# A change to a kernel

A Trainium2 kernel in raw Bass. Each change is traced through the code before it is run; then its result is given, and at the end why.

## The inputs

The reference program's inputs, by name, type and shape:

~~~text
L0_attn_x: float32 [16, 256, 128]
L0_attn_W: float32 [128, 384]
L0_ffn_router_w: float32 [8, 128]
L0_ffn_rg: float32 [8, 128, 512]
L0_ffn_ru: float32 [8, 128, 512]
L0_ffn_rd: float32 [8, 512, 128]
L0_ffn_sg: float32 [128, 1024]
L0_ffn_su: float32 [128, 1024]
L0_ffn_sd: float32 [1024, 128]
L1_attn_in_proj_weight: float32 [384, 128]
L1_attn_in_proj_bias: float32 [384]
L1_attn_out_proj_weight: float32 [128, 128]
L1_attn_out_proj_bias: float32 [128]
L1_ffn_w_red: float32 [128, 16]
L1_ffn_wg: float32 [8, 16]
L1_ffn_w1: float32 [8, 128, 512]
L1_ffn_b1: float32 [8, 512]
L1_ffn_w2: float32 [8, 512, 128]
L1_ffn_b2: float32 [8, 128]
~~~

## The kernel

This version passes the check below. Parts that the changes do not touch are left out, as marked.

~~~python
from contextlib import ExitStack
import numpy as np
import concourse.bass as bass
import concourse.mybir as mybir
F32 = mybir.dt.float32
BF16 = mybir.dt.bfloat16
I32 = mybir.dt.int32
U32 = mybir.dt.uint32
ALU = mybir.AluOpType
ACT = mybir.ActivationFunctionType
AX = mybir.AxisListType.X
P = 128
BATCH, SEQ, D = 16, 256, 128
T = BATCH * SEQ
NT = T // P
QT = SEQ // P
LN_EPS = 1e-5
# ... lines 18 to 24 left out
GT = 4
NG = NT // GT
BIG = 3e38
NH, HD = 16, 8
# ... lines 29 to 37 left out
FULL = 4
CLAMPED = 9
# ... lines 40 to 46 stand in the diff
NO_TOKEN = 1 << 20
W_ALL = 2 * I1 + I1 // P + D
EXP_LAG = 25
COMBINE_0, COMBINE_1, STATS, VARIANCE, NORM, TURN, HT, QKV, QK_COPY, VALUES = -41, -40, -39, -38, -33, -30, -29, -26, -25, -19
SPLIT_MAX_0, SPLIT_MAX_1, TURN_MAX, COPY_MAX = NH + 1, NH + 2, NH + 4, NH + 5
# ... lines 52 to 59 stand in the diff
        bits = int(np.array(rest, np.float32).view(np.uint32))
        bits = (bits + 0x7FFF + ((bits >> 16) & 1)) & 0xFFFF0000
        part = np.array(bits, np.uint32).view(np.float32)
        parts.append(float(part))
# ... lines 64 to 67 left out
STRIP = [sum(BIAS_PARTS[:h]) for h in range(FULL)] + [sum(BIAS_PARTS[FULL:h]) for h in range(FULL, CLAMPED)]
def bias_from(h, k):
    return 0 if h < FULL else (P * k + int(MAX_BIAS / SLOPES[h]) + 1) // 2 * 2
def batch_at(slot, offset):
    c, r = divmod(slot - offset, NH)
    return c if r == 0 and 0 <= c < BATCH else None
# ... lines 74 to 76 left out
def alive(b, n):
    return not isinstance(b, int) or 0 <= b < n
def pipelined(eng, step, n, lag, peel=2, places=2, ahead=0):
    for b in range(peel):
        step(b, b % places)
    with eng.Fori(peel // places, (n - ahead) // places) as i:
        for k in range(places):
            step(places * i + k, k)
    for b in range(n - ahead, n + lag):
        step(b, b % places)
# ... lines 87 to 90 left out
def _build(nc, t, ctx):
    def sb(name, shape, dt=F32):
        return ctx.enter_context(nc.sbuf_tensor(name, shape, dt))
# ... lines 94 to 100 stand in the diff
    var = sb("var", [P, NT])
    rstd = sb("rstd", [P, NT])
    ln_tmp = sb("ln_tmp", [P, 4, NT])
    token_no = sb("token_no", [P, NT])
    minus_half = sb("minus_half", [P, NT])
# ... lines 106 to 113 left out
    rt = [sb(f"rt{k}", [P, NT, E0])[:] for k in range(6)]
    rs = [sb(f"rs{k}", [P, NT])[:] for k in range(8)]
# ... lines 116 to 124 left out
    bo = sb("bo", [P, D])
    w_redT = sb("w_redT", [GD, D])
    wgT = sb("wgT", [GD, E1])
    wg_all = sb("wg_all", [P, E1, GD])
    w_gate = sb("w_gate", [P, E1])
    inv_norm = sb("inv_norm", [P, E1])
# ... lines 131 to 138 stand in the diff
    back_row = sb("back_row", [P, E0, CT, 1], U32)
# ... lines 140 to 146 stand in the diff
        n = int(np.prod(shape[1:])) * (2 if dt == BF16 else 4) // 4
        a = arena[:, used[0]:used[0] + n]
        used[0] += n
        assert used[0] <= ARENA, used
        if dt != F32:
            a = a.bitcast(dt)
        if len(shape) > 2:
            names = "abcde"[:len(shape) - 1]
            a = a.rearrange(f"p ({' '.join(names)}) -> p {' '.join(names)}",
                            **{n: m for n, m in zip(names[1:], shape[2:])})
        return a
# ... lines 158 to 211 left out
    oTu = carve([P, NH // HG, SEQ])
    rinv3 = carve([P, QT, NH])
# ... lines 214 to 219 stand in the diff
    rel = carve([P, SEQ + P])
# ... lines 221 to 224 left out
    one_row = carve([P, SEQ], BF16)
# ... lines 226 to 236 stand in the diff
    gj = carve([P, 2, I1 // P, P])
# ... lines 238 to 243 left out
    const_done = sem("const_done")
    stats_done = sem("stats_done")
    var_done = sem("var_done")
    rstd_done = sem("rstd_done")
# ... lines 248 to 306 left out
    h3_done = sem("h3_done")
# ... lines 308 to 311 left out
    qk3_done = sem("qk3_done")
# ... lines 313 to 325 left out
    max_rows_done = sem("max_rows_done")
# ... lines 327 to 335 left out
    o3_done = sem("o3_done")
# ... lines 337 to 344 stand in the diff
    prefill5 = sem("prefill5")
    sq_done = sem("sq_done")
    norm_root = sem("norm_root")
    gate_mm = sem("gate_mm")
    gate_done = sem("gate_done")
    h5_done = sem("h5_done")
    tr5 = sem("tr5")
    h5T_done = sem("h5T_done")
    router5_mm = sem("router5_mm")
    less_done = sem("less_done")
    exp5_done = sem("exp5_done")
# ... lines 356 to 363 stand in the diff
    trj = sem("trj")
# ... lines 365 to 370 left out
    stored = [sem(f"stored{k}") for k in range(2)]
    xg_dram = nc.dram_tensor("xg_rows", (SLOTS + 2 * T, ID_ROW), F32).ap()
    back_dram = nc.dram_tensor("back_rows", (2 * T, D), F32).ap()
    sorted_dram = nc.dram_tensor("sorted_rows", (TILES * P, ROW), F32).ap()
    out_rows = t["out"].rearrange("b s d -> (b s) d")
    part_dram = nc.dram_tensor("qk_parts", (2, 2, PARTS, P, SEQ), BF16).ap()
    def wait_apart(eng, *waits):
        for s, v in waits:
            eng.wait_ge(s, v)
            eng.sem_inc(waits_met, 1)
# ... lines 381 to 386 left out
    def _(sp):
# ... lines 388 to 398 left out
        for dst, src in ((w_redT[:], t["w_redT"]), (wgT[:], t["wgT"]), (wg_all[:], t["wg"].partition_broadcast(P))):
            sp.dma_start(dst, src).then_inc(gate_in, 16)
        sp.wait_ge(empty_set, 2)
        sp.dma_start(sorted_dram.rearrange("(p n) d -> p n d", p=P),
                     empty_row[:].unsqueeze(1).to_broadcast([P, TILES, ROW])).then_inc(prefill5, 16)
        sp.dma_start(xg_dram[0:SLOTS].rearrange("(p n) d -> p n d", p=P),
                     empty_row[:, 0:ID_ROW].unsqueeze(1).to_broadcast([P, SLOTS // P, ID_ROW])).then_inc(prefill, 16)
        sp.dma_start(back_dram.rearrange("(p n) d -> p n d", p=P),
                     empty_row[:, 0:D].unsqueeze(1).to_broadcast([P, 2 * T // P, D])).then_inc(prefill, 16)
# ... lines 408 to 428 left out
        def replicate(c):
            wait_apart(sp, (parts_done, c + 1), *([(qk3_in[(c - 2) % RING], 192 * ((c - 2) // RING + 1))] if c >= 2 else []))
            sp.dma_start(part_dram[c % 2].rearrange("w a p t -> p (w a) t"), part.rearrange("p w a t -> p (w a) t")).then_inc(parts_out[c % 2], 16)
            wait_apart(sp, (parts_out[c % 2], 16 * (c // 2 + 1)), *([(st3_mm, NH * (c - RING + 1))] if c >= RING else []))
# ... lines 433 to 443 left out
        def send_max(c):
            wait_apart(sp, (max_rows_done, c + 1))
            sp.dma_start(qs[MROW:KALL, c % RING], max_rows[0:PARTS * NH, c % 2]).then_inc(max_in[c % 2], 16)
# ... lines 447 to 451 left out
        for r in range(RING):
            for dst, first, src in ((qs, LIN, q_row), (qs, LIN + PARTS, slope_rows), (ks, LIN, slope_rows),
                                    (ks, LIN + PARTS, k_row), (ks, MROW, one_row)):
                sp.dma_start(dst[first:first + PARTS, r], src[0:PARTS * NH]).then_inc(rows_in, 16)
# ... lines 456 to 466 left out
        sp.wait_ge(st3_mm, NH * BATCH)
# ... lines 468 to 471 left out
        def sorted_rows(j, p):
# ... lines 473 to 483 stand in the diff
        nc.gpsimd.memset(keep[:], 1.0).then_inc(const_zero, 1)
        nc.gpsimd.memset(minus_half[:], -0.5).then_inc(const_zero, 1)
        pool.wait_ge(const_zero, 3)
        nc.gpsimd.affine_select(out=ident[:], in_=ident[:], compare_op=ALU.not_equal, fill=1.0, base=0,
                                pattern=[[-1, P]], channel_multiplier=1).then_inc(const_done, 1)
        nc.gpsimd.affine_select(out=keep[:], in_=keep[:], compare_op=ALU.is_ge, fill=0.0, base=0,
                                pattern=[[-P, QT], [1, SEQ]], channel_multiplier=-1).then_inc(const_done, 1)
        def rsqrt(n):
            pool.wait_ge(var_done, n + 1)
            nc.gpsimd.tensor_tensor(rstd[:], var[:], minus_half[:], ALU.pow).then_inc(rstd_done, 1)
# ... lines 494 to 502 left out
        nc.gpsimd.iota(spare_slot[:], pattern=[[2 * P, NT], [1, 2]], base=SLOTS, channel_multiplier=2,
                       allow_small_or_imprecise_dtypes=True).then_inc(const_done, 1)
# ... lines 505 to 507 left out
        nc.gpsimd.memset(half[:], 0.5)
        nc.gpsimd.iota(tile_no[:], pattern=[[1, TILES], [0, E1]], base=0, channel_multiplier=0,
# ... lines 510 to 515 stand in the diff
        nc.gpsimd.memset(slope_row[:], 0.0).then_inc(slope_set, 1)
        pool.wait_ge(slope_set, 1)
        for h in range(FULL, NH):
# ... lines 519 to 521 left out
        nc.gpsimd.tensor_copy(ident_b[:], ident[:]).then_inc(slope_set, 1)
        rsqrt(1)
        pool.wait_ge(ms_done, 1)
        nc.gpsimd.tensor_tensor(r_rms, r_rms, minus_half[:], ALU.pow).then_inc(rms_done, 1)
        def keep_rows(g, p):
# ... lines 527 to 532 stand in the diff
                    pool.wait_ge(sent[k], 32 * i)
                nc.gpsimd.tensor_copy(send_rows[:, k, :, 0:D], xf[:, bass.ds(4 * i + k, 1), :].to_broadcast([P, 2, D]))
# ... lines 535 to 537 left out
            for k in range(4):
                for j in range(2):
                    nc.gpsimd.indirect_dma_start(out=xg_dram, out_offset=bass.IndirectOffsetOnAxis(ap=send_slot[:, k, j:j + 1], axis=0),
                                                 in_=send_rows[:, k, j, :], in_offset=None).then_inc(sent[k], 16)
# ... lines 542 to 551 left out
        def bias_strips():
            pool.wait_ge(slope_in, 16)
            strip(nc.gpsimd.iota(rel, pattern=[[1, SEQ + P]], base=-P, channel_multiplier=-1, allow_small_or_imprecise_dtypes=True))
            for h in range(CLAMPED):
                rest, rest2, n = bias_r, bias_f, BIAS_PARTS[h]
                if h < FULL:
                    parts = [strip_a[:, STRIP[h] + a, :] for a in range(n)]
                    f, r, src = bias_f, bias_r, rel
                    strip(nc.gpsimd.tensor_scalar(f, src, SLOPES[h], MAX_BIAS, ALU.mult, ALU.min))
                else:
                    parts = [strip_b[:, STRIP[h] + a, :] for a in range(n)]
# ... lines 563 to 575 left out
            nc.gpsimd.tensor_scalar(slope_rows[0:n], one_row[0:n], slope_col[:, 0:1], None, ALU.mult).then_inc(rows_set, 1)
# ... lines 577 to 593 left out
        def root(c):
            pool.wait_ge(var3_done, c + 1)
            nc.gpsimd.tensor_tensor(rstd3[:, c % 2], mv[:, c % 2, :, 2], minus_half[:, 0:QT], ALU.pow).then_inc(rstd3_done, 1)
        def parts(c):
            wait_apart(pool, (qk3_done, c + 1), *([(parts_out[(c - 1) % 2], 16 * ((c - 1) // 2 + 1))] if c >= 1 else []))
            nc.gpsimd.tensor_copy(part[:, :, 0, :], qkf).then_inc(split, 1)
            wait_apart(pool, (split, 3 * c + 1))
            nc.gpsimd.tensor_tensor(qkf, qkf, part[:, :, 0, :], ALU.subtract).then_inc(split, 1)
            wait_apart(pool, (split, 3 * c + 2))
# ... lines 603 to 627 stand in the diff
                                         in_=rj[:, p, :], in_offset=None, bounds_check=T - 1,
# ... lines 629 to 638 stand in the diff
    def eo_count(e, p):
        return 8 * CT * (e - p)
    @block.vector
    def _(dve):
        def link(ins):
            chain[0] += 1
            ins.then_inc(dve_chain, 1)
            dve.wait_ge(dve_chain, chain[0])
        def norm_stats():
            m0, m1 = stats[:, :, 1], stats[:, :, 4]
            v0, v1 = stats[:, :, 2], stats[:, :, 5]
            link(nc.vector.tensor_tensor(ln_tmp[:, 0, :], m0, m1, ALU.add))
            nc.vector.tensor_scalar(mean[:], ln_tmp[:, 0, :], 0.5, None, ALU.mult)
            link(nc.vector.tensor_tensor(ln_tmp[:, 1, :], m0, m1, ALU.subtract))
            link(nc.vector.tensor_tensor(ln_tmp[:, 2, :], ln_tmp[:, 1, :], ln_tmp[:, 1, :], ALU.mult))
            nc.vector.tensor_tensor(ln_tmp[:, 3, :], v0, v1, ALU.add)
            link(nc.vector.tensor_scalar(ln_tmp[:, 2, :], ln_tmp[:, 2, :], D / 4.0, None, ALU.mult))
            link(nc.vector.tensor_tensor(ln_tmp[:, 3, :], ln_tmp[:, 2, :], ln_tmp[:, 3, :], ALU.add))
            nc.vector.tensor_scalar(var[:], ln_tmp[:, 3, :], 1.0 / D, LN_EPS, ALU.mult,
                                    ALU.add).then_inc(var_done, 1)
# ... lines 659 to 667 left out
        dve.wait_ge(rstd_done, 1)
        dve.wait_ge(const_done, 2)
# ... lines 670 to 713 left out
        dve.wait_ge(rstd_done, 2)
# ... lines 715 to 717 left out
        nc.vector.tensor_scalar(r_rms, ln_tmp[:, 0, :], RMS_EPS, None, ALU.add).then_inc(ms_done, 1)
# ... lines 719 to 743 left out
        def ranks(out, counted):
# ... lines 745 to 747 left out
            for e in range(E0):
                last = nc.vector.tensor_tensor_scan(upto[:, :, e], ones_t[:], totals[:, :, e], 0.0, ALU.mult, ALU.add)
# ... lines 750 to 755 stand in the diff
        logits, rest, rank = rt[0], rt[1], rt[2]
        link(nc.vector.tensor_tensor(logits, bank[6][:, 0:256].rearrange("p (t e) -> p t e", e=E0),
                                     r_rms.unsqueeze(2).to_broadcast([P, NT, E0]), ALU.mult))
        first_max(logits, 0, oh[:, 0], rs[0], rs[1])
        link(nc.vector.scalar_tensor_tensor(out=rest, in0=oh[:, 0], scalar=-BIG, in1=logits, op0=ALU.mult, op1=ALU.add))
# ... lines 761 to 766 stand in the diff
        weight = rk[0]
        nc.vector.tensor_copy(weight[:, :, 0], rs[7])
        link(nc.vector.tensor_tensor(weight[:, :, 1], rs[5], rs[7], ALU.mult))
# ... lines 770 to 780 left out
        link(nc.vector.tensor_tensor(goes, goes, spare_slot[:], ALU.subtract))
        link(nc.vector.tensor_tensor(goes, goes, fits, ALU.mult))
# ... lines 783 to 788 stand in the diff
                dve.wait_ge(down_mm, free)
            nc.vector.tensor_tensor(out, sil[:, k, 0:out.shape[1]], bank[4 + k][:, 0:out.shape[1]], ALU.mult).then_inc(hid_done, 1)
        def shared(g, p):
            for c in range(8):
# ... lines 793 to 795 left out
                if c == 4 and alive(d, NG):
                    dve.wait_ge(down_mm, d + 1)
                    xs = x[:, bass.ds(GT * d, GT), :]
                    nc.vector.tensor_tensor(xs, bank[6 + q][:].rearrange("p (j d) -> p j d", d=D), xs, ALU.add).then_inc(down_read, 1)
        pipelined(dve, shared, NG, 1, 4)
        def routed(s, p):
            e, q = s - 1, 1 - p
            for k in range(8):
                if alive(e, E0):
                    c, half = k // 2, k % 2
# ... lines 806 to 844 left out
        def norm3(c):
# ... lines 846 to 851 left out
            last.then_inc(h3_done, 1)
        def values(c):
            dve.wait_ge(v3_mm, c + 1)
            if c >= RING:
                dve.wait_ge(pv3_mm, NH // HG * (c - RING + 1))
# ... lines 857 to 870 left out
        def max_parts_0(c):
            wait_apart(dve, (max3_done, NH * (c + 1)), *([(max_tr, c)] if c >= 1 else []))
# ... lines 873 to 875 left out
            nc.vector.tensor_tensor(max_rest, nm, max_part[:, :, 0, :], ALU.subtract).then_inc(max_split, 1)
        def max_parts_1(c):
# ... lines 878 to 880 left out
            nc.vector.tensor_tensor(max_part[:, :, 2, :], max_rest, max_part[:, :, 1, :], ALU.subtract).then_inc(max_parts_done, 1)
        def divide(e, u):
            sums = bank[5][:].rearrange("p (n d) -> p n d", d=TILE)
            dve.wait_ge(ob_tr, QT * e + u + 1)
            nc.vector.reciprocal(rinv3[:, u], sums[:, :, HD]).then_inc(rinv3_done, 1)
            if u == 0 and e >= 1:
                dve.wait_ge(oT3_tr, e)
            dve.wait_ge(rinv3_done, QT * e + u + 1)
# ... lines 889 to 906 stand in the diff
                row_max(n)
            if (c := batch_at(slot3, SPLIT_MAX_0)) is not None:
# ... lines 909 to 921 left out
            if (c := batch_at(slot3, VALUES)) is not None:
                values(c)
            if (c := batch_at(slot3, DIVIDE_0)) is not None:
# ... lines 925 to 966 stand in the diff
        ranks(rank, count5_mm)
        counts, first, upto = tile_rs[:, 0], tile_rs[:, 1], tile_rs[:, 2]
        link(nc.vector.tensor_scalar(counts, rt[5][:, NT - 1, :], float(P - 1), None, ALU.add))
# ... lines 970 to 972 left out
        link(nc.vector.tensor_tensor_scan(upto, ones_t[:, 0:E1], counts, 0.0, ALU.mult, ALU.add))
        link(nc.vector.tensor_tensor(first, upto, counts, ALU.subtract))
        link(nc.vector.tensor_scalar(upto, first, float(P), None, ALU.mult))
# ... lines 976 to 992 stand in the diff
            if alive(j, TILES):
                if alive(j - 4, TILES):
                    dve.wait_ge(y_done, j - 3)
                e = dve.value_load(tile_expert[0:1, bass.ds(j, 1)], min_val=0, max_val=E1 - 1)
                nc.vector.tensor_copy(w_own[:, p % 4], w_all[:, bass.ds(e, 1), :].rearrange("p a w -> p (a w)")).then_inc(own_done, 1)
# ... lines 998 to 1005 stand in the diff
                nc.vector.tensor_tensor(yj[:, q2], bank[4 + q2][:, 0:D], w_own[:, q, 2 * I1 + I1 // P:W_ALL], ALU.add).then_inc(y_done, 1)
                if alive(c - 2, TILES):
                    dve.wait_ge(stored[q2], 8 * (c - q2))
                dve.wait_ge(y_done, c + 1)
# ... lines 1010 to 1016 stand in the diff
            c = b - 2
            if alive(c, BATCH):
# ... lines 1019 to 1022 left out
                for u in range(QT):
                    last = nc.scalar.activation(probs[:, p, u, :], scores[:, p, u, :], ACT.Exp, scale=-1.0,
                                                bias=negmax[:, p, u:u + 1], accum_out=rowsum[:, p, u:u + 1])
                last.then_inc(exp_done, 1)
            if alive(b, BATCH):
# ... lines 1028 to 1030 left out
                nc.scalar.activation(hT[:, p], psum_T(p), ACT.Copy).then_inc(hT_done, 1)
            if alive(c, BATCH):
# ... lines 1033 to 1035 left out
                nc.scalar.activation(probsT[:].rearrange("p u k -> p (u k)"), bank[5][:], ACT.Copy).then_inc(pT_done, 1)
            if alive(b, BATCH):
# ... lines 1038 to 1040 left out
                nc.scalar.activation(qk[:, p].rearrange("p a k -> p (a k)"), bank[1][:], ACT.Copy).then_inc(qk_done, 1)
# ... lines 1042 to 1044 left out
                nc.scalar.activation(v[:, p].rearrange("p u d -> p (u d)"), psum_V(p), ACT.Copy).then_inc(v_done, 1)
        pipelined(act, step, BATCH, 2, 4)
        def keep_xT(g, p):
            act.wait_ge(xft_done, g + 1)
            nc.scalar.activation(xfT[:, bass.ds(GT * P * g, GT * P)], xf_tile[:, p], ACT.Copy).then_inc(xfT_done, 1)
        pipelined(act, keep_xT, NG, 0)
        act.wait_ge(d12_done, 1)
        nc.scalar.activation(rs[5], rs[4], ACT.Exp).then_inc(e2_done, 1)
# ... lines 1053 to 1061 left out
        def routed(s, p):
            if alive(s, E0):
# ... lines 1064 to 1067 left out
                nc.scalar.activation(xgT[:, p, 512:CAP], bank[1][:, 0:P], ACT.Copy).then_inc(xgT_done, 1)
# ... lines 1069 to 1078 left out
        def keep_group(g):
# ... lines 1080 to 1083 left out
            nc.scalar.activation(oTu[:, k, :], bank[4][:, 0:SEQ], ACT.Copy).then_inc(po_copied, 1)
        def turned(c):
# ... lines 1086 to 1088 left out
            nc.scalar.activation(hT3, bank[6][:, 0:SEQ], ACT.Copy).then_inc(hT3_done, 1)
        def copy_qk(c):
# ... lines 1091 to 1094 left out
            nc.scalar.activation(qkf[:, 1], bank[7][:, SEQ:2 * SEQ], ACT.Identity, bias=bqk[:, 1:2]).then_inc(qk3_done, 1)
        def copy_max(c):
# ... lines 1097 to 1099 left out
            nc.scalar.activation(max_rows[0:PARTS * NH, c % 2], bank[7][0:PARTS * NH, 0:P].bitcast(BF16), ACT.Copy).then_inc(max_rows_done, 1)
        def copy_oT(e):
            act.wait_ge(oT3_tr, e + 1)
# ... lines 1103 to 1108 stand in the diff
                exponent(n)
            n = head_at(slot3, EXP_LAG + 4)
            if n is not None and n % HG == HG - 1:
# ... lines 1112 to 1114 left out
            if (c := batch_at(slot3, QK_COPY)) is not None:
                copy_qk(c)
            if (c := batch_at(slot3, COPY_MAX)) is not None:
# ... lines 1118 to 1123 stand in the diff
            if alive(j, TILES):
                act.wait_ge(trj, j + 1)
                if alive(j - 2, TILES):
                    act.wait_ge(up_mm, j - 1)
                nc.scalar.activation(hjT[:, p % 2], bank[p % 2][:, 0:P], ACT.Copy).then_inc(hjT_done, 1)
            c, q, q2 = j - 1, (p - 1) % 4, (p - 1) % 2
            if alive(c, TILES):
                act.wait_ge(up_mm, c + 1)
                if alive(c - 2, TILES):
                    act.wait_ge(down5_mm, c - 1)
                for f in range(I1 // P):
# ... lines 1135 to 1141 stand in the diff
        pe.wait_ge(w_in, 16)
        def step(b, p):
# ... lines 1144 to 1196 left out
        def route(g, p):
# ... lines 1198 to 1205 left out
            if alive(c, NG):
                pe.wait_ge(xft_done, c + 1)
                for j in range(GT):
                    last = nc.tensor.matmul(bank[6][:, bass.ds(E0 * (GT * c + j), E0)], xf_tile[:, q, P * j:P * j + P],
# ... lines 1210 to 1215 stand in the diff
                             start=True, stop=True).then_inc(counted, 1)
        pe.wait_ge(w_shared_in, 48)
# ... lines 1218 to 1222 left out
        def shared(g, p):
            for c in range(8):
                if alive(g, NG):
                    if c == 0:
                        pe.wait_ge(xfT_done, g + 1)
                    gate_up(8 * g + c, c % 2, 512, w_sg[:, P * c:P * c + P], w_su[:, P * c:P * c + P],
# ... lines 1229 to 1234 stand in the diff
                    pe.wait_ge(hid_done, 8 * (d + 1))
# ... lines 1236 to 1245 left out
        def routed(s, p):
# ... lines 1247 to 1254 left out
            for k in range(8):
                if alive(e, E0):
                    c, half = k // 2, k % 2
# ... lines 1258 to 1274 left out
        def turn(c):
            pe.wait_ge(h3_done, c + 1)
# ... lines 1277 to 1281 left out
        def project(c):
            pe.wait_ge(hT3_done, c + 1)
            if c >= 1:
                pe.wait_ge(qk3_done, c)
                pe.wait_ge(v3_done, c)
            if c >= 3:
                pe.wait_ge(max_rows_done, c - 2)
# ... lines 1289 to 1305 left out
        def turn_max(c):
            pe.wait_ge(max_parts_done, c + 1)
# ... lines 1308 to 1313 stand in the diff
            last.then_inc(max_tr, 1)
        def score_turned(n):
            c, h = divmod(n, NH)
# ... lines 1317 to 1344 left out
            last.then_inc(pv3_mm, 1)
# ... lines 1346 to 1352 stand in the diff
                last = nc.tensor.transpose(bank[5][:, P * g:P * g + P], oTu[:, g, P * u:P * u + P], ident[:])
# ... lines 1354 to 1359 left out
        def project_out(e):
            pe.wait_ge(oT3_done, e + 1)
# ... lines 1362 to 1367 stand in the diff
                score(n)
            n = head_at(slot3, EXP_LAG)
            if n is not None:
# ... lines 1371 to 1382 left out
            if (c := batch_at(slot3, TURN_1)) is not None:
                turn_back(c, 1)
            if (c := batch_at(slot3, TURN_OUT)) is not None:
# ... lines 1386 to 1412 stand in the diff
            if alive(j, TILES):
                pe.wait_ge(hj_done, j + 1)
                if alive(j - 2, TILES):
                    pe.wait_ge(hjT_done, j - 1)
                nc.tensor.transpose(bank[p % 2][:, 0:P], hj[:, p % 2], ident[:]).then_inc(trj, 1)
# ... lines 1418 to 1428 left out
            if alive(c, TILES):
                pe.wait_ge(gelu_done, c + 1)
                if alive(c - 2, TILES):
                    pe.wait_ge(y_done, c - 1)
                for f in range(I1 // P):
# ... lines 1434 to 1440 stand in the diff
def layout(inputs):
# ... lines 1442 to 1471 left out
~~~

## The check

Each version is built for the chip and then run in the instruction-level simulator with its race detector on. The run must end, and the outputs must be finite and agree with the reference within bounds. A version can fail by a data race, a semaphore race, a deadlock, NaN or inf, wrong values, a read of memory that it has not written, or a refusal by the build. The simulator fills memory that was never written with NaN and refuses most reads of bytes that still belong to an earlier tile.

## Change 1, to the kernel above

~~~diff
--- before.py
+++ after.py
@@ -40,7 +40,7 @@
 RING = 4
 QK_SCALE = float(HD) ** -0.5
 E1, I1, GD = 8, 512, 16
-TILES = NT + E1
+TILES = NT + E1 - 1
 ROW = D + 4
 XR = 8
 ID_ROW = D + 1
@@ -52,8 +52,10 @@
 BACK = NH - 1 + EXP_LAG + 5
 TURN_0, DIVIDE_0, TURN_1, DIVIDE_1 = BACK, BACK + 1, BACK + 3, BACK + 6
 TURN_OUT, COPY_OUT, OUT = BACK + 8, BACK + 9, BACK + 11
-RESIDUAL_0, RESIDUAL_1, RESIDUAL_STATS = BACK + 14, BACK + 15, BACK + 19
-FIRST_SLOT, LAST_SLOT = COMBINE_0, NH * (BATCH - 1) + RESIDUAL_STATS + 1
+RESIDUAL, RESIDUAL_STATS, RESIDUAL_VARIANCE = BACK + 14, BACK + 15, BACK + 19
+NORM_5, TURN_5, COPY_5, ROUTER_5, LOGITS_5 = BACK + 22, BACK + 27, BACK + 28, BACK + 30, BACK + 31
+ROOT_LAG = 5
+FIRST_SLOT, LAST_SLOT = COMBINE_0, NH * (BATCH - 1) + LOGITS_5 + 1
 def bf16_parts(value):
     parts, rest = [], np.float32(value)
     for _ in range(PARTS):
@@ -94,7 +96,8 @@
     def sem(name):
         return ctx.enter_context(nc.semaphore(name))
     bank = [ctx.enter_context(nc.psum_tensor(f"bank{n}", [P, 512], F32)) for n in range(8)]
-    x = sb("x", [P, NT, D])
+    xw = sb("xw", [P, NT, ROW])
+    x = xw[:, :, 0:D]
     ident = sb("ident", [P, P])
     stats = sb("stats", [P, NT, 6])
     mean = sb("mean", [P, NT])
@@ -131,8 +134,8 @@
     half = sb("half", [P, E1])
     tile_no = sb("tile_no", [P, TILES, E1])
     empty_row = sb("empty_row", [P, ROW])
-    send5_slot = sb("send5_slot", [P, 4, 1], U32)
-    slot5 = sb("slot5", [P, NT], U32)
+    slot5 = sb("slot5", [P, NT, 1], U32)
+    lg5 = sb("lg5", [P, NT, E1])
     n_int = sb("n_int", [P, E1], I32)
     tile_expert = sb("tile_expert", [P, TILES], I32)
     token = sb("token", [P, 2, 1], U32)
@@ -140,7 +143,7 @@
     ident_b = sb("ident_b", [P, P], BF16)
     slope_row = sb("slope_row", [1, PARTS * NH])
     slope_col = sb("slope_col", [PARTS * NH, 1])
-    ARENA = 37190
+    ARENA = 37040
     arena = sb("arena", [P, ARENA])
     used = [0]
     def carve(shape, dt=F32):
@@ -214,6 +217,10 @@
     o3 = carve([P, QT, D])
     oT3 = carve([P, SEQ])
     prT3 = carve([P, 2 * HG, QT, SEQ])
+    bn5 = carve([P, 2, QT, 6])
+    mv5 = carve([P, 2, QT, 2])
+    h5 = carve([P, 2, QT, D])
+    h5T = carve([P, SEQ])
     used[0] = max(used[0], after_routed)
     strip_a = carve([P, sum(BIAS_PARTS[:FULL]), SEQ + P], BF16)
     strip_b = carve([P, sum(BIAS_PARTS[FULL:]), SEQ], BF16)
@@ -226,11 +233,7 @@
     slope_rows = carve([P, SEQ], BF16)
     used[0] = 0
     w_all = carve([P, E1, W_ALL])
-    h5 = carve([P, 2, GT, D])
-    h5T = carve([P, 2, GT * P])
     w_own = carve([P, 4, W_ALL])
-    extra = carve([P, NT, 4])
-    send5 = carve([P, 4, ROW])
     xr = carve([P, XR, ROW])
     hj = carve([P, 2, D])
     hjT = carve([P, 2, P])
@@ -337,8 +340,13 @@
     oT3_tr = sem("oT3_tr")
     oT3_done = sem("oT3_done")
     out3_mm = sem("out3_mm")
-    res3_a = sem("res3_a")
+    bo_done = sem("bo_done")
     res3_done = sem("res3_done")
+    st5_done = sem("st5_done")
+    var5_done = sem("var5_done")
+    root5_step = sem("root5_step")
+    rstd5_done = sem("rstd5_done")
+    lg5_done = sem("lg5_done")
     gate_in = sem("gate_in")
     w_all_in = sem("w_all_in")
     empty_set = sem("empty_set")
@@ -356,8 +364,7 @@
     picked5 = sem("picked5")
     count5_mm = sem("count5_mm")
     slots5_done = sem("slots5_done")
-    staged5 = sem("staged5")
-    sent5 = [sem(f"sent5{k}") for k in range(4)]
+    sent5 = sem("sent5")
     xr_in = [sem(f"xr_in{k}") for k in range(XR)]
     hj_done = sem("hj_done")
     own_done = sem("own_done")
@@ -473,11 +480,10 @@
             if alive(j - XR, TILES):
                 sp.wait_ge(rj_done, j - XR + 1)
             sp.dma_start(xr[:, p], sorted_dram[bass.ds(P * j, P)]).then_inc(xr_in[p], 16)
-        for k in range(4):
-            sp.wait_ge(sent5[k], 16 * NT // 4)
-        pipelined(sp, sorted_rows, TILES, 0, XR, XR)
+        sp.wait_ge(sent5, 16 * NT)
+        pipelined(sp, sorted_rows, TILES, 0, XR, XR - 1)
         for k in range(2):
-            sp.wait_ge(stored[k], 16 * TILES // 2)
+            sp.wait_ge(stored[k], 16 * ((TILES + 1 - k) // 2))
     @block.gpsimd
     def _(pool):
         nc.gpsimd.memset(ident[:], 0.0).then_inc(const_zero, 1)
@@ -510,6 +516,8 @@
                        allow_small_or_imprecise_dtypes=True)
         nc.gpsimd.iota(token_no[:], pattern=[[P, NT]], base=0, channel_multiplier=1,
                        allow_small_or_imprecise_dtypes=True).then_inc(const_done, 1)
+        pool.wait_ge(const_done, 4)
+        nc.gpsimd.tensor_copy(xw[:, :, D], token_no[:])
         rsqrt(0)
         nc.gpsimd.iota(alibi[:, 0, :], pattern=[[-1, SEQ + P]], base=P, channel_multiplier=1,
                        allow_small_or_imprecise_dtypes=True).then_inc(alibi_done, 1)
@@ -527,6 +535,8 @@
             wait_apart(pool, (h4_done, g + 1))
             nc.gpsimd.tensor_copy(xf[:, bass.ds(GT * g, GT), :], h4[:, p]).then_inc(xf_done, 1)
         pipelined(pool, keep_rows, NG, 0)
+        pool.wait_ge(sq_done, 1)
+        nc.gpsimd.tensor_tensor(inv_norm[:], inv_norm[:], half[:], ALU.pow).then_inc(norm_root, 1)
         def send(i):
             for k in range(4):
                 if not isinstance(i, int):
@@ -603,25 +613,32 @@
             nc.gpsimd.tensor_copy(part[:, :, 1, :], qkf).then_inc(split, 1)
             wait_apart(pool, (split, 3 * c + 3))
             nc.gpsimd.tensor_tensor(part[:, :, 2, :], qkf, part[:, :, 1, :], ALU.subtract).then_inc(parts_done, 1)
+        def output_bias(c):
+            pool.wait_ge(h3_done, c + 1)
+            xs = x[:, QT * c:QT * c + QT, :]
+            nc.gpsimd.tensor_tensor(xs, xs, bo[:].unsqueeze(1).to_broadcast([P, QT, D]), ALU.add).then_inc(bo_done, 1)
+        def root5(e):
+            shift, scale = xw[:, QT * e:QT * e + QT, D + 2], xw[:, QT * e:QT * e + QT, D + 3]
+            pool.wait_ge(var5_done, e + 1)
+            nc.gpsimd.tensor_scalar(scale, mv5[:, e % 2, :, 1], LN_EPS, None, ALU.add).then_inc(root5_step, 1)
+            nc.gpsimd.tensor_scalar(shift, mv5[:, e % 2, :, 0], -1.0, None, ALU.mult).then_inc(root5_step, 1)
+            pool.wait_ge(root5_step, 3 * e + 2)
+            nc.gpsimd.tensor_tensor(scale, scale, minus_half[:, 0:QT], ALU.pow).then_inc(root5_step, 1)
+            pool.wait_ge(root5_step, 3 * e + 3)
+            nc.gpsimd.tensor_tensor(shift, shift, scale, ALU.mult).then_inc(rstd5_done, 1)
         root(0)
-        for c in range(BATCH):
-            parts(c)
+        for c in range(BATCH + ROOT_LAG):
+            if alive(c, BATCH):
+                parts(c)
             if alive(c + 1, BATCH):
                 root(c + 1)
-        rsqrt(2)
-        pool.wait_ge(sq_done, 1)
-        nc.gpsimd.tensor_tensor(inv_norm[:], inv_norm[:], half[:], ALU.pow).then_inc(norm_root, 1)
+            if alive(c, BATCH):
+                output_bias(c)
+            if alive(c - ROOT_LAG, BATCH):
+                root5(c - ROOT_LAG)
         def send_sorted(i):
-            for k in range(4):
-                if not isinstance(i, int):
-                    pool.wait_ge(sent5[k], 16 * i)
-                nc.gpsimd.tensor_copy(send5[:, k, 0:D], x[:, 4 * i + k, :])
-                nc.gpsimd.tensor_copy(send5[:, k, D:ROW], extra[:, 4 * i + k, :])
-                nc.gpsimd.tensor_copy(send5_slot[:, k, :], slot5[:, bass.ds(4 * i + k, 1)]).then_inc(staged5, 1)
-            wait_apart(pool, (staged5, 4 * i + 4))
-            for k in range(4):
-                nc.gpsimd.indirect_dma_start(out=sorted_dram, out_offset=bass.IndirectOffsetOnAxis(ap=send5_slot[:, k, :], axis=0),
-                                             in_=send5[:, k, :], in_offset=None).then_inc(sent5[k], 16)
+            nc.gpsimd.indirect_dma_start(out=sorted_dram, out_offset=bass.IndirectOffsetOnAxis(ap=slot5[:, i, :], axis=0),
+                                         in_=xw[:, i, :], in_offset=None).then_inc(sent5, 16)
         def store(j, p):
             wait_apart(pool, (rj_done, j + 1))
             nc.gpsimd.indirect_dma_start(out=out_rows, out_offset=bass.IndirectOffsetOnAxis(ap=token[:, p, :], axis=0),
@@ -629,10 +646,9 @@
                                          oob_is_err=False).then_inc(stored[p], 16)
         pool.wait_ge(slots5_done, 1)
         pool.wait_ge(prefill5, 16)
-        send_sorted(0)
-        with pool.Fori(1, NT // 4) as i:
+        for i in range(NT):
             send_sorted(i)
-        pipelined(pool, store, TILES, 0)
+        pipelined(pool, store, TILES, 0, 2, 2, 1)
     chain = [0]
     def hidden_e(p):
         return hidden[:, p].rearrange("p c t -> p (c t)")[:, 0:I0 // P * CAP].rearrange("p (c t) -> p c t", t=CAP)
@@ -750,6 +766,9 @@
             link(last)
             link(nc.vector.tensor_tensor(out, upto, totals, ALU.subtract))
             link(nc.vector.tensor_tensor(out, out, bank[7][:, 0:256].rearrange("p (t e) -> p t e", e=E0), ALU.add))
+        dve.wait_ge(gate_in, 48)
+        link(nc.vector.tensor_tensor(wg_all[:], wg_all[:], wg_all[:], ALU.mult))
+        nc.vector.tensor_reduce(inv_norm[:], wg_all[:], AX, ALU.add).then_inc(sq_done, 1)
         dve.wait_ge(router_mm, NG)
         dve.wait_ge(rms_done, 1)
         dve.wait_ge(const_done, 3)
@@ -761,6 +780,8 @@
         first_max(rest, 1, oh[:, 1], rs[2], rs[3])
         nc.vector.tensor_tensor(rs[4], rs[3], rs[1], ALU.subtract).then_inc(d12_done, 1)
         nc.vector.tensor_tensor(picked_b, oh[:, 0], oh[:, 1], ALU.add).then_inc(picked, 1)
+        dve.wait_ge(gate_mm, 1)
+        nc.vector.tensor_copy(w_gate[:], bank[7][:, 0:E1]).then_inc(gate_done, 1)
         dve.wait_ge(e2_done, 1)
         link(nc.vector.tensor_scalar(rs[6], rs[5], 1.0, None, ALU.add))
         link(nc.vector.reciprocal(rs[7], rs[6]))
@@ -783,6 +804,10 @@
         link(nc.vector.tensor_tensor(goes, goes, spare_slot[:], ALU.add))
         nc.vector.tensor_tensor(gate_w[:], weight, fits, ALU.mult)
         nc.vector.tensor_copy(slot[:], goes).then_inc(slots_done, 1)
+        dve.wait_ge(norm_root, 1)
+        link(nc.vector.tensor_scalar(inv_norm[:], inv_norm[:], 1e-4, None, ALU.max))
+        link(nc.vector.reciprocal(inv_norm[:], inv_norm[:]))
+        nc.vector.tensor_tensor(w_gate[:], w_gate[:], inv_norm[:], ALU.mult).then_inc(gate_done, 1)
         def product(n, k, out, free):
             dve.wait_ge(sil_done, n + 1)
             if free is not None:
@@ -889,18 +914,20 @@
             nc.vector.tensor_tensor(o3[:, u].rearrange("p (h d) -> p h d", d=HD), sums[:, :, 0:HD],
                                     rinv3[:, u].unsqueeze(2).to_broadcast([P, NH, HD]), ALU.mult).then_inc(o3_done, 1)
         def residual(e):
+            dve.wait_ge(bo_done, e + 1)
             dve.wait_ge(out3_mm, e + 1)
             xs = x[:, QT * e:QT * e + QT, :]
-            nc.vector.tensor_tensor(xs, bank[5][:, 0:SEQ].rearrange("p (u d) -> p u d", d=D), xs, ALU.add).then_inc(res3_a, 1)
-        def residual_bias(e):
-            dve.wait_ge(res3_a, 2 * e + 1)
-            xs = x[:, QT * e:QT * e + QT, :]
-            nc.vector.tensor_tensor(xs, xs, bo[:].unsqueeze(1).to_broadcast([P, QT, D]), ALU.add).then_inc(res3_a, 1)
+            nc.vector.tensor_tensor(xs, bank[5][:, 0:SEQ].rearrange("p (u d) -> p u d", d=D), xs, ALU.add).then_inc(res3_done, 1)
         def residual_stats(e):
-            wait_apart(dve, (res3_a, 2 * e + 2))
-            for u in range(QT):
-                last = nc.vector.bn_stats(stats[:, 2 * e + u, :], x[:, 2 * e + u, :])
-            last.then_inc(res3_done, 1)
+            wait_apart(dve, (res3_done, e + 1))
+            for u in range(QT):
+                last = nc.vector.bn_stats(bn5[:, e % 2, u, :], x[:, QT * e + u, :])
+            last.then_inc(st5_done, 1)
+        def residual_variance(e):
+            wait_apart(dve, (st5_done, e + 1), *([(rstd5_done, e - 1)] if e >= 2 else []))
+            for u in range(QT):
+                last = nc.vector.bn_aggr(mv5[:, e % 2, u, :], bn5[:, e % 2, u, :])
+            last.then_inc(var5_done, 1)
         for slot3 in range(FIRST_SLOT, LAST_SLOT):
             n = head_at(slot3, 1)
             if n is not None:
@@ -925,42 +952,14 @@
                 divide(c, 0)
             if (c := batch_at(slot3, DIVIDE_1)) is not None:
                 divide(c, 1)
-            if (c := batch_at(slot3, RESIDUAL_0)) is not None:
+            if (c := batch_at(slot3, RESIDUAL)) is not None:
                 residual(c)
-            if (c := batch_at(slot3, RESIDUAL_1)) is not None:
-                residual_bias(c)
             if (c := batch_at(slot3, RESIDUAL_STATS)) is not None:
                 residual_stats(c)
-        dve.wait_ge(res3_done, BATCH)
-        norm_stats()
-        dve.wait_ge(gate_in, 48)
-        link(nc.vector.tensor_tensor(wg_all[:], wg_all[:], wg_all[:], ALU.mult))
-        nc.vector.tensor_reduce(inv_norm[:], wg_all[:], AX, ALU.add).then_inc(sq_done, 1)
-        dve.wait_ge(gate_mm, 1)
-        nc.vector.tensor_copy(w_gate[:], bank[7][:, 0:E1]).then_inc(gate_done, 1)
-        dve.wait_ge(norm_root, 1)
-        link(nc.vector.tensor_scalar(inv_norm[:], inv_norm[:], 1e-4, None, ALU.max))
-        link(nc.vector.reciprocal(inv_norm[:], inv_norm[:]))
-        dve.wait_ge(rstd_done, 3)
-        def norm5(g, p):
-            if alive(g, NG):
-                if alive(g - 2, NG):
-                    dve.wait_ge(tr5, g - 1)
-                for j in range(GT):
-                    last = nc.vector.tensor_scalar(h5[:, p, j, :], x[:, GT * g + j, :], mean[:, bass.ds(GT * g + j, 1)],
-                                                   rstd[:, bass.ds(GT * g + j, 1)], ALU.subtract, ALU.mult)
-                last.then_inc(h5_done, 1)
-            c, q = g - 1, 1 - p
-            if alive(c, NG):
-                dve.wait_ge(tr5, c + 1)
-                if alive(c - 2, NG):
-                    dve.wait_ge(router5_mm, c - 1)
-                nc.vector.tensor_copy(h5T[:, q, :], bank[q][:]).then_inc(h5T_done, 1)
-        pipelined(dve, norm5, NG, 1, 4)
-        dve.wait_ge(router5_mm, NG)
-        logits, less, rank = rt[0], rt[1], rt[2]
-        link(nc.vector.tensor_tensor(logits, bank[6][:, 0:256].rearrange("p (t e) -> p t e", e=E1),
-                                     inv_norm[:].unsqueeze(1).to_broadcast([P, NT, E1]), ALU.mult))
+            if (c := batch_at(slot3, RESIDUAL_VARIANCE)) is not None:
+                residual_variance(c)
+        dve.wait_ge(lg5_done, BATCH)
+        logits, less, rank = lg5[:], rt[1], rt[2]
         first_max(logits, 0, oh[:, 0], rs[0], rs[1])
         nc.vector.tensor_copy(picked_b, oh[:, 0]).then_inc(picked5, 1)
         nc.vector.tensor_tensor(less, logits, rs[1].unsqueeze(2).to_broadcast([P, NT, E1]), ALU.subtract).then_inc(less_done, 1)
@@ -976,17 +975,14 @@
         link(nc.vector.tensor_tensor(rank, rank, upto.unsqueeze(1).to_broadcast([P, NT, E1]), ALU.add))
         link(nc.vector.tensor_tensor(rank, rank, oh[:, 0], ALU.mult))
         link(nc.vector.tensor_reduce(rs[2], rank, AX, ALU.add))
-        nc.vector.tensor_copy(slot5[:], rs[2])
+        nc.vector.tensor_copy(slot5[:, :, 0], rs[2])
         tiles = tile_no[:]
         link(nc.vector.tensor_tensor(tiles, tiles, first.unsqueeze(1).to_broadcast([P, TILES, E1]), ALU.is_ge))
         link(nc.vector.tensor_reduce(owner, tiles, AX, ALU.add))
         nc.vector.tensor_scalar(tile_expert[:], owner, -1.0, None, ALU.add)
         dve.wait_ge(exp5_done, 1)
         link(nc.vector.tensor_reduce(rs[3], less, AX, ALU.add))
-        nc.vector.reciprocal(extra[:, :, 1], rs[3])
-        nc.vector.tensor_copy(extra[:, :, 0], token_no[:])
-        nc.vector.tensor_copy(extra[:, :, 2], mean[:])
-        nc.vector.tensor_copy(extra[:, :, 3], rstd[:]).then_inc(slots5_done, 1)
+        nc.vector.reciprocal(xw[:, :, D + 1], rs[3]).then_inc(slots5_done, 1)
         dve.wait_ge(w_all_in, 64)
         dve.wait_ge(slots5_done, 1)
         def tile_step(j, p):
@@ -998,8 +994,8 @@
                 dve.wait_ge(xr_in[p], 16 // XR * (j - p) + 16)
                 if alive(j - 2, TILES):
                     dve.wait_ge(trj, j - 1)
-                nc.vector.tensor_scalar(hj[:, p % 2], xr[:, p, 0:D], xr[:, p, D + 2:D + 3], xr[:, p, D + 3:D + 4],
-                                        ALU.subtract, ALU.mult).then_inc(hj_done, 1)
+                nc.vector.tensor_scalar(hj[:, p % 2], xr[:, p, 0:D], xr[:, p, D + 3:D + 4], xr[:, p, D + 2:D + 3],
+                                        ALU.mult, ALU.add).then_inc(hj_done, 1)
             c, q, q2, r = j - 3, (p + 1) % 4, (p + 1) % 2, (p - 3) % XR
             if alive(c, TILES):
                 dve.wait_ge(down5_mm, c + 1)
@@ -1010,7 +1006,7 @@
                 nc.vector.tensor_copy(token[:, q2], xr[:, r, D:D + 1])
                 nc.vector.scalar_tensor_tensor(out=rj[:, q2], in0=yj[:, q2], scalar=xr[:, r, D + 1:D + 2],
                                                in1=xr[:, r, 0:D], op0=ALU.mult, op1=ALU.add).then_inc(rj_done, 1)
-        pipelined(dve, tile_step, TILES, 3, XR, XR)
+        pipelined(dve, tile_step, TILES, 3, XR, XR, XR - 1)
     @block.scalar
     def _(act):
         def step(b, p):
@@ -1103,6 +1099,23 @@
             if e >= 1:
                 act.wait_ge(out3_mm, e)
             nc.scalar.activation(oT3, bank[5][:, 0:SEQ], ACT.Copy).then_inc(oT3_done, 1)
+        def norm5(e):
+            act.wait_ge(rstd5_done, e + 1)
+            if e >= 2:
+                act.wait_ge(tr5, e - 1)
+            for u in range(QT):
+                i = QT * e + u
+                last = nc.scalar.activation(h5[:, e % 2, u, :], x[:, i, :], ACT.Identity, scale=xw[:, i, D + 3:D + 4],
+                                            bias=xw[:, i, D + 2:D + 3])
+            last.then_inc(h5_done, 1)
+        def turned5(e):
+            act.wait_ge(tr5, e + 1)
+            if e >= 1:
+                act.wait_ge(router5_mm, e)
+            nc.scalar.activation(h5T, bank[7][:, 0:SEQ], ACT.Copy).then_inc(h5T_done, 1)
+        def keep_logits(e):
+            act.wait_ge(router5_mm, e + 1)
+            nc.scalar.activation(lg5[:, QT * e:QT * e + QT, :].rearrange("p t e -> p (t e)"), bank[7][:, SEQ:SEQ + QT * E1], ACT.Copy).then_inc(lg5_done, 1)
         for slot3 in range(FIRST_SLOT, LAST_SLOT):
             n = head_at(slot3, EXP_LAG + 1)
             if n is not None:
@@ -1118,6 +1131,12 @@
                 copy_max(c)
             if (c := batch_at(slot3, COPY_OUT)) is not None:
                 copy_oT(c)
+            if (c := batch_at(slot3, NORM_5)) is not None:
+                norm5(c)
+            if (c := batch_at(slot3, COPY_5)) is not None:
+                turned5(c)
+            if (c := batch_at(slot3, LOGITS_5)) is not None:
+                keep_logits(c)
         act.wait_ge(less_done, 1)
         nc.scalar.activation(rt[1], rt[1], ACT.Exp).then_inc(exp5_done, 1)
         def tile_step(j, p):
@@ -1135,7 +1154,7 @@
                     last = nc.scalar.activation(gj[:, q2, f, :], bank[2 + q2][:, P * f:P * f + P], ACT.Gelu,
                                                 bias=w_own[:, q, 2 * I1 + f:2 * I1 + f + 1])
                 last.then_inc(gelu_done, 1)
-        pipelined(act, tile_step, TILES, 1, 4, 4)
+        pipelined(act, tile_step, TILES, 1, 4, 4, 3)
     @block.tensor
     def _(pe):
         pe.wait_ge(const_done, 2)
@@ -1210,6 +1229,8 @@
                                             w_router, start=True, stop=True)
                 last.then_inc(router_mm, 1)
         pipelined(pe, route, NG, 1, 4)
+        pe.wait_ge(gate_in, 48)
+        nc.tensor.matmul(bank[7][:, 0:E1], w_redT[:], wgT[:], start=True, stop=True).then_inc(gate_mm, 1)
         def count(counted):
             nc.tensor.matmul(bank[7][:, 0:256], upper[:], picked_b.rearrange("p t e -> p (t e)"), start=True, stop=True)
             nc.tensor.matmul(bank[7][:, 256:512], ones_b[:], picked_b.rearrange("p t e -> p (t e)"),
@@ -1229,6 +1250,7 @@
                             xfT[:, bass.ds(512 * g, 512)])
                 if isinstance(g, int) and g == 0 and c == 1:
                     pe.wait_ge(picked, 1)
+                    pe.wait_ge(gate_done, 1)
                     count(count_mm)
                 d, q = g - 1, 1 - p
                 if c == 1 and alive(d, NG):
@@ -1308,6 +1330,8 @@
             if c >= 1:
                 pe.wait_ge(max_rows_done, c)
             pe.wait_ge(qk3_done, min(c + 3, BATCH))
+            if c >= 4:
+                pe.wait_ge(lg5_done, c - 3)
             for u in range(QT):
                 last = nc.tensor.transpose(bank[7][0:PARTS * NH, P // 2 * u:P // 2 * u + P // 2].bitcast(BF16),
                                            max_part[:, u].rearrange("p a h -> p (a h)"), ident_b[:])
@@ -1346,7 +1370,7 @@
         def turn_back(e, u):
             pe.wait_ge(po_copied, NH // HG * (e + 1))
             if u == 0 and e >= 1:
-                pe.wait_ge(res3_a, 2 * e - 1)
+                pe.wait_ge(res3_done, e)
             if u > 0:
                 pe.wait_ge(o3_done, QT * e + u)
             for g in range(NH // HG):
@@ -1362,6 +1386,22 @@
             for u in range(QT):
                 last = nc.tensor.matmul(bank[5][:, D * u:D * u + D], oT3[:, P * u:P * u + P], w_out[:], start=True, stop=True)
             last.then_inc(out3_mm, 1)
+        def turn5(e):
+            pe.wait_ge(h5_done, e + 1)
+            pe.wait_ge(qk3_done, min(e + 7, BATCH))
+            pe.wait_ge(max_rows_done, min(e + 4, BATCH))
+            if e >= 1:
+                pe.wait_ge(lg5_done, e)
+            for u in range(QT):
+                last = nc.tensor.transpose(bank[7][:, P * u:P * u + P], h5[:, e % 2, u, :], ident[:])
+            last.then_inc(tr5, 1)
+        def route5(e):
+            if e == 0:
+                pe.wait_ge(gate_done, 2)
+            pe.wait_ge(h5T_done, e + 1)
+            for u in range(QT):
+                last = nc.tensor.matmul(bank[7][:, SEQ + E1 * u:SEQ + E1 * u + E1], h5T[:, P * u:P * u + P], w_gate[:], start=True, stop=True)
+            last.then_inc(router5_mm, 1)
         for slot3 in range(FIRST_SLOT, LAST_SLOT):
             n = head_at(slot3, 0)
             if n is not None:
@@ -1386,27 +1426,10 @@
                 turn_out(c)
             if (c := batch_at(slot3, OUT)) is not None:
                 project_out(c)
-        pe.wait_ge(res3_done, BATCH)
-        pe.wait_ge(gate_in, 48)
-        nc.tensor.matmul(bank[7][:, 0:E1], w_redT[:], wgT[:], start=True, stop=True).then_inc(gate_mm, 1)
-        def route5(g, p):
-            if alive(g, NG):
-                pe.wait_ge(h5_done, g + 1)
-                if alive(g - 2, NG):
-                    pe.wait_ge(h5T_done, g - 1)
-                for j in range(GT):
-                    last = nc.tensor.transpose(bank[p][:, P * j:P * j + P], h5[:, p, j, :], ident[:])
-                last.then_inc(tr5, 1)
-            c, q = g - 1, 1 - p
-            if alive(c, NG):
-                if isinstance(c, int) and c == 0:
-                    pe.wait_ge(gate_done, 1)
-                pe.wait_ge(h5T_done, c + 1)
-                for j in range(GT):
-                    last = nc.tensor.matmul(bank[6][:, bass.ds(E1 * (GT * c + j), E1)], h5T[:, q, P * j:P * j + P],
-                                            w_gate[:], start=True, stop=True)
-                last.then_inc(router5_mm, 1)
-        pipelined(pe, route5, NG, 1, 4)
+            if (c := batch_at(slot3, TURN_5)) is not None:
+                turn5(c)
+            if (c := batch_at(slot3, ROUTER_5)) is not None:
+                route5(c)
         pe.wait_ge(picked5, 1)
         count(count5_mm)
         def tile_step(j, p):
@@ -1434,7 +1457,7 @@
                     last = nc.tensor.matmul(bank[4 + q2][:, 0:D], gj[:, q2, f, :], w_own[:, q, I1 + D * f:I1 + D * f + D],
                                             start=(f == 0), stop=(f == I1 // P - 1))
                 last.then_inc(down5_mm, 1)
-        pipelined(pe, tile_step, TILES, 2, 4, 4)
+        pipelined(pe, tile_step, TILES, 2, 4, 4, 3)
 _INS = ["L0_attn_x", "L0_attn_W", "L0_ffn_router_w", "L0_ffn_rg", "L0_ffn_ru", "L0_ffn_rd", "L0_ffn_sg", "L0_ffn_su",
         "L0_ffn_sd", "L1_attn_in_proj_weight", "L1_attn_in_proj_bias", "L1_attn_out_proj_weight",
         "L1_attn_out_proj_bias", "L1_ffn_w_red", "L1_ffn_wg", "L1_ffn_w1", "L1_ffn_b1", "L1_ffn_w2", "L1_ffn_b2"]
~~~

### Trace

**Step 1. Hunks in order.**
- `TILES` 40→39.
- Slot constants: `RESIDUAL`=59, `RESIDUAL_STATS`=60, `RESIDUAL_VARIANCE`=64, `NORM_5`=67, `TURN_5`=72, `COPY_5`=73, `ROUTER_5`=75, `LOGITS_5`=76 (`BACK`=45). `ROOT_LAG`=5, `LAST_SLOT`=317.
- `xw` [P,32,132], with `x` its first 128 columns. `slot5` gains an axis, `lg5` is new, `send5_slot` goes.
- `ARENA` 37190→37040. `bn5, mv5, h5, h5T` are carved in the attention region; old `h5, h5T, extra, send5` go.
- Semaphores: `res3_a`, `staged5` and four `sent5` go; `bo_done, st5_done, var5_done, root5_step, rstd5_done, lg5_done` and one `sent5` arrive.
- SP: final waits and peeling. Pool: token column, early `inv_norm` root, `output_bias`, `root5`, direct scatter, odd store count.
- DVE: gate work early, residual split, per-batch variance, `norm5` removed, new scalar columns, peeling.
- ACT: `norm5, turned5, keep_logits`. PE: gate matmul early, `turn5, route5` on bank 7, changed waits.

**Step 2. Are 39 tiles enough?** The padded count is the sum of floor((n_e+127)/128), at most (4096+8·127)/128 = 39.94, so 39. Every slot stays below 39·128.

**Step 3. Peeled loops with n=39.** SP, 8 places, ahead 7: peel 0..7, `Fori(1,4)` gives 8..31, tail 32..38. DVE has the same body and tail 32..41. ACT, ahead 3: peel 0..3, `Fori(1,9)` gives 4..35, tail 36..39. PE's tail is 36..40. Pool stores: 0,1, then 2..37, then 38. No tile is skipped or repeated, and `b % places` agrees with the loop's k since tails start at multiples of places. Store totals: 16·20=320 for k=0 and 16·19=304 for k=1, matching 20 even and 19 odd tiles.

**Step 4. Space.** Named buffers grow by 128+256 words and lose 4+8+1+1; the arena loses 150. Net growth is 220 words, 880 bytes. The total and the arena peak depend on left-out carves, so neither can be formed. Semaphores: seven added, six removed.

**Step 5. Row columns.** Who writes D..D+3 before the scatter reads 132 columns? D: `tensor_copy(xw[:, :, D], token_no[:])`. D+1: `reciprocal(xw[:, :, D + 1], rs[3])`, which raises `slots5_done`. D+2 and D+3: `root5`. The token copy has no increment, but later Pool completions (`rstd_done`) reach DVE and return through `slots5_done`. Its wait `const_done, 4` counts two selects, `spare_slot`, then `token_no`; lines 494-502 and 505-507 are unseen, though DVE's wait of 3 for `spare_slot` fits this count. `tile_step` computes x·(D+3)+(D+2), with D+2 = -mean·rstd: the same normalization.

**Step 6. Does 32 DMAs on one semaphore matter?** SP waits for 16·32=512, the full total, so no partial count is trusted. Destination slots are distinct, and `prefill5` was waited for. `slot5[:, i, :]` is [P,1], and the source row is `ROW` wide.

**Step 7. Early gate.** PE waits `gate_in, 48`, writes bank 7 columns 0..7, and raises `gate_mm`. DVE copies and raises `gate_done` to 1; `count` waits for it before rewriting bank 7. Earlier DVE readers precede the last `xft_done` that `route` waits for. Pool takes the root after `keep_rows`, once `sq_done` arrives, before the sends. DVE needs it only after `slots_done`. Scaling column e of `w_gate` by `inv_norm[e]` equals scaling the logits. The DVE copy and multiply have linked operations between them. PE's `route5(0)` waits `gate_done, 2`. No cycle appears, although SP lines 388-398 are unseen.

**Step 8. Output bias on Pool.** Could it alter x before `norm3` reads it? `pool.wait_ge(h3_done, c + 1)` stands first, and `residual(c)` waits `bo_done, c+1`. Who guarantees `bo` is loaded? The load's wait is left out. Before `output_bias(0)`, Pool has passed `h3_done` 1 and `qk3_done` 1, so startup waits of DVE, PE and ACT made before those points are all inherited. No gap is visible.

**Step 9. Root counts.** e=0: `root5_step` reaches 2, wait 2, then 3, wait 3. e=7: waits 23 and 24. e=15: 47 and 48. For `mv5[e%2]`, variance(e) waits `rstd5_done` e-1, hence root5(e-2). `bn_aggr` puts mean at 0 and variance at 1. `bn5` is reused after variance(e-2), slot 16e+32, with stats at 16e+60; that variance's completion is implied by the same `rstd5_done` chain by then, since x of e-2 reached later stages, and the queue is in order.

**Step 10. Can Pool's new wait close a cycle?** Take c=10: parts(10) needs ACT slot 135; root(11) needs DVE slot 138; output_bias(10) needs slot 127; root5(5) needs DVE slot 144. norm3(11), at DVE slot 143, needs root(11), already issued. parts(11) needs ACT slot 151, later than 144. ACT `norm5(5)` is at slot 147. DVE slot 144 needs scores of batches up to 8, from parts(8). First trip c=5 gives root5(0); last c=20 gives root5(15). Nothing waits on a later Pool item.

**Step 11. Bank 7, the tightest share.** Modulo 16: turn_max 4, copy_max 5, project 6, copy_qk 7, turn5 8, copy 9, route5 11, logits 12.
- turn5(0), slot 72: project(6) was at 70, needing `qk3_done` 7; turn_max(3) at 68, needing `max_rows_done` 4. The code has e+7 and e+4.
- turn_max(4), slot 84: logits(0) at 76, `lg5_done` 1 = c-3.
- project(7), slot 86: waits `max_rows_done` 5, so turn_max(4) was copied, which itself followed `lg5_done` 1.
- e=12: turn5 at 264, after turn_max(15) at 260; the min gives 16 for both.
- route5 waits `h5T_done`, so ACT's read of bank 7 is over; turn5(e) waits `lg5_done` e.

Every producer is in an earlier slot, so no deadlock follows either.

**Step 12. ACT buffers.** `h5[e%2]` waits `tr5` e-1; `h5T` waits `router5_mm` e. Scale and bias are [P,1] operands, legal on ScalarE: the Trainium skill's ScalarE page on activation LUTs allows pointer operands for both. logits(15) is at slot 316, inside range(…,317).

**Step 13. Bank 5 and the overlay.** turn_back(e) waits `res3_done` e, raised by residual(e-1) at 16e+43, before slot 16e+45. `w_all` keeps offset 0 and size 9248 words; its loading starts after `st3_mm` 256. The new `h5` follows `prT3`; its offset rests on left-out carves. `w_own` and `xr` move down but are written only after `slots5_done` or `sent5`, both after `lg5_done` 16. `count` follows `picked5`, after all bank 7 reads.

**Step 14. Weighing.** No printed line gives a fault. Remaining risks are unseen: arena total, `const_done` count, uses of `x` as a dense tensor, and the offset of `h5`. The riskiest new access is turn5 and route5 in bank 7, closed by `pe.wait_ge(lg5_done, c - 3)` with turn5's two min-waits. The forecast is a pass.

Verdict before the run: it passes the check (chance of passing: 82 in 100).

### Result

The version failed with a data race.

~~~text
RaceCondition: Single-core race (core 0)
WRITE(arena) without proper synchronization with prior op READ(arena) which is DVE instruction #1996, but this WRITE is only synchronized with DVE instructions through #1994. The current op is SDMA packets on HWDGE queue of SP (qSPDynamicHW) engines 0,1,2,3,4,5,6,7,8,9,10,11,12,13,14,15 (#324 on engine 0).
Prior Instruction I-5649 : DVE TensorScalarPtr wait:S[xr_in0]>=16 out=[dt.float32@arena_set+14928:[[37040, 128], [1, 128]]] in=[dt.float32@arena_set+13872:[[37040, 128], [1, 128]], dt.float32@arena_set+14003:[[37040, 128], [1, 1]], dt.float32@arena_set+14002:[[37040, 128], [1, 1]]] op0=AluOpType.mult reverse0=False op1=AluOpType.add reverse1=False apply_transpose=False is_tensor_scalar_addr=False is_scalar_tensor_tensor=False is_tensor_tensor_scan=False negate_second_output=False  update:S[hj_done]++1
Current Instruction I-605 :  SP DMACopy out=[dt.float32@arena_set+13872:[[37040, 128], [1, 132]]] in=[dt.float32@sorted_rows_set+118272:[[132, 128], [1, 132]]] queue=qSPDynamicHW mode=Copy oob_is_err=True cce_op=AluOpType.bypass single_packet=False ant_dge_precooked=True  update:S[xr_in0]+=16
~~~

## Trying a fix

The write is SP's load, from offset 118272 = 132·128·7 of the sorted rows: tile 7. It lands at arena 13872 = 9248 + 4·1156, the start of `xr[:, 0]`, which DVE's `hj` instruction reads for tile 0 after `xr_in0` 16. `pipelined` takes `peel, places, ahead` in that order, so `TILES, 0, XR, XR - 1` means 8 peeled steps, 7 places and ahead 0. `7 % 7` is 0, while `alive(j - XR, TILES)` is false for tile 7, so no `rj_done` wait protects place 0. The changed SP call sets this off; step 3 read it as 8 places, ahead 7. A repair must restore 8 places, matching DVE, and pass 7 as ahead. A wait would leave the places mismatched. The other changed `pipelined` calls already name both.

~~~diff
--- before.py
+++ after.py
@@ -482,5 +482,5 @@
             sp.dma_start(xr[:, p], sorted_dram[bass.ds(P * j, P)]).then_inc(xr_in[p], 16)
         sp.wait_ge(sent5, 16 * NT)
-        pipelined(sp, sorted_rows, TILES, 0, XR, XR - 1)
+        pipelined(sp, sorted_rows, TILES, 0, XR, XR, XR - 1)
         for k in range(2):
             sp.wait_ge(stored[k], 16 * ((TILES + 1 - k) // 2))
~~~

SP now peels 0..7, loops over 8..31 and ends with 32..38, each tile in place j % 8 as DVE expects, and tile 8 waits for `rj_done` 1 before it reuses place 0. No space or semaphore is added. The failing run had already got past the scatters, so the attention phase is largely cleared. The remaining risk lies in the later tiles, the odd tail and the final values, none of which that run reached; the counts there agree, so a pass is likely. Chance of passing: 90 in 100.

The patched version passed the check.

The patched version passed (it was not run on a chip), which confirms SP's argument list as the fault, along with the tail and final values that the forecast left open. The patch cures the fault: each row tile is loaded once, into the place that DVE reads. It gives up nothing of the change and adds no wait beyond the guard already in `sorted_rows`. The printed code shows no better place to mend.

## Why change 1 failed

The rule comes from the code: `def pipelined(eng, step, n, lag, peel=2, places=2, ahead=0)`. Before the change the SP call ended in `XR, XR` with `TILES` 40, so peel and places were equal, the places divided the count, and every reuse of a place came after its `rj_done` wait.

The shifted argument does more than the race shows. `Fori(1, 5)` covers 7 to 34, so tile 7 is issued again, and its guard asks only for `rj_done` 0. Which of the two issues was caught is not stated; the peel is likely. `range(39, 39)` is empty, so tiles 35 to 38 are never loaded.

A chip would be harmed: tile 0's rows can be replaced under the read. The code also leaves `xr_in[7]` without any increment while DVE waits for 16 on it, a certain hang (not run).

The trace in hindsight. Step 3 gave SP the iteration counts of the DVE call `pipelined(dve, tile_step, TILES, 3, XR, XR, XR - 1)`, which has one argument more. Its sentence "No tile is skipped or repeated" therefore fails both ways for SP. The DVE, ACT, PE and Pool counts in that step hold.

Step 9's reason for `bn5` holds, through other engines. `residual(e)` waits `out3_mm` e+1 before `residual_stats(e)`; PE's `project_out(e)` follows `turn5(e-2)`, which waits `h5_done` e-1, and ACT raises that only after `rstd5_done` e-1, so root5(e-2) and variance(e-2) are complete. The patched version keeps those lines.

Step 14 sent the remaining risk to unseen lines, although the deciding call and helper are printed.

To carry over. When a change adds a trailing positional argument to several calls of a loop helper, bind every call separately to the signature, then list the first peeled, loop and tail indices with their buffer slots, checking that producer and consumer name the same buffer slot for each index and that every reuse of a slot is guarded.
